# A change to a kernel

A Trainium2 kernel in Tile. Each change is traced through the code before it is run; then its result is given, and at the end why.

## The inputs

From the reference program:

~~~python
kernel_name = 'mk_conv_seq_d2_conv_nchw64_685f7f'
~~~

The reference program's inputs, by name, type and shape:

~~~text
x: float32 [32, 64, 56, 56]
L0_conv_W2: float32 [8, 8, 36]
L0_conv_b2: float32 [64]
L0_conv_W3: float32 [8, 8, 120]
L0_conv_b3: float32 [64]
L0_conv_beta2: float32 [1, 64, 1, 1]
L0_conv_beta3: float32 [1, 64, 1, 1]
L1_conv_w_inside: float32 [64, 64, 1, 1]
L1_conv_gamma1: float32 [64]
L1_conv_beta1: float32 [64]
L1_conv_mean1: float32 [64]
L1_conv_var1: float32 [64]
L1_conv_w_dw: float32 [64, 1, 3, 3]
L1_conv_gamma2: float32 [64]
L1_conv_beta2: float32 [64]
L1_conv_mean2: float32 [64]
L1_conv_var2: float32 [64]
~~~

## The kernel

This version passes the check below.

~~~python
from contextlib import ExitStack
import numpy as np
import concourse.bass as bass
import concourse.tile as tile
from concourse import mybir
from concourse._compat import with_exitstack
FP = mybir.dt.float32
AF = mybir.ActivationFunctionType
ALU = mybir.AluOpType
AX = mybir.AxisListType
PSUM = bass.MemoryType.PSUM
G = 8
CPG = 8
C = G * CPG
CRED = C // 2
H = W = 56
N = H * W
CH = 7 * W
NCH = N // CH
HALF = NCH // 2
QT = 128
NQ = N // QT
TAIL = N - NQ * QT
BANK = 512
QB = 32
QW = N // 4
NBL = -(-QW // QB)
CG = C + 1
PER = BANK // CG
NK = 3
AUX = (NBL - NK * PER) * CG
NPC = -(-N // (BANK - AUX))
PCH = -(-N // NPC)
PCS = [(p, min(PCH, N - p)) for p in range(0, N, PCH)]
NROT = 6
EXT = CPG + NROT - 1
GM = 3
EPS = 1e-5
CONV3_SCALE = 0.1
STEPS = [
    (0, [0, 2, 4, 5]),
    (1, [0, 2, 4, 1]),
    (2, [0, 2, 4, 5]),
    (3, [0, 2, 4, 1]),
    (4, []),
]
NSLOT = 4
NRND = 5
NPROD = sum(1 + len(bs) for _, bs in STEPS)
PERM = np.array([(h * 4 + gl) * CPG + i for h in range(2) for i in range(CPG) for gl in range(4)])
COLS = ["b2", "beta2_0", "b3", "beta3_0", "gamma2", "beta2", "mean2", "var2"]
ROWS = ["beta2_0", "beta3_0", "gamma1", "beta1", "mean1", "var1"]
@with_exitstack
def tile_poly_conv_attention(
    ctx: ExitStack,
    tc: tile.TileContext,
    x: bass.AP,
    wpoly: bass.AP,
    wi: bass.AP,
    wd: bass.AP,
    cols: bass.AP,
    rows: bass.AP,
    out: bass.AP,
):
    nc = tc.nc
    B = out.shape[0]
    NP = B // 2
    IT = 2 * NQ + 1
    before = {}
    def pin(i):
        i = getattr(i, "ins", i)
        if i.engine in before:
            tc.add_manual_dep(
                i,
                before[i.engine],
                mybir.DependencyInfo(mybir.DependencyClass.NoSync, mybir.DependencyReason.DATA),
                reason="order",
            )
        before[i.engine] = i.name
    class Pinned:
        def __init__(self, eng):
            self.eng = eng
        def __getattr__(self, op):
            f = getattr(self.eng, op)
            def call(*args, **kw):
                i = f(*args, **kw)
                pin(i)
                return i
            return call
    pe, dve, act, pool, sync = map(Pinned, (nc.tensor, nc.vector, nc.scalar, nc.gpsimd, nc.sync))
    const = ctx.enter_context(tc.tile_pool(name="const", bufs=1))
    xp = ctx.enter_context(tc.tile_pool(name="xp", bufs=2))
    prp = ctx.enter_context(tc.tile_pool(name="prp", bufs=8))
    yp = ctx.enter_context(tc.tile_pool(name="yp", bufs=1))
    thp = ctx.enter_context(tc.tile_pool(name="thp", bufs=1))
    ep = ctx.enter_context(tc.tile_pool(name="ep", bufs=5))
    rp = ctx.enter_context(tc.tile_pool(name="rp", bufs=1))
    sp = ctx.enter_context(tc.tile_pool(name="sp", bufs=5))
    ps = ctx.enter_context(tc.tile_pool(name="ps", bufs=1, space=PSUM))
    pa = ctx.enter_context(tc.tile_pool(name="pa", bufs=1, space=PSUM))
    px = ctx.enter_context(tc.tile_pool(name="px", bufs=1, space=PSUM))
    wq = const.tile([128, NRND, 2, 32], FP, name="wq")
    w4 = const.tile([128, 128], FP, name="w4")
    at = 0
    for s, (_, bs) in enumerate(STEPS):
        for h in range(2) if s < NSLOT else ():
            act.dma_start(
                out=wq[s::NSLOT, :, h, :],
                in_=wpoly[h * 32 : h * 32 + 32, at : at + NRND, h * 32 : h * 32 + 32],
            )
        if s == NSLOT:
            act.dma_start(out=w4, in_=wpoly[:, at, :])
        at += 1 + len(bs)
    colt = const.tile([128, len(COLS)], FP, name="colt")
    wdt = const.tile([128, 9], FP, name="wdt")
    wit = const.tile([128, C], FP, name="wit")
    rowt = const.tile([128, len(ROWS), C], FP, name="rowt")
    act.dma_start(out=rowt, in_=rows.partition_broadcast(128))
    for half in (0, C):
        act.dma_start(out=colt[half : half + C, :], in_=cols)
        act.dma_start(out=wdt[half : half + C, :], in_=wd)
        act.dma_start(out=wit[half : half + C, :], in_=wi)
    ax = px.tile([128, BANK], FP, name="ax")
    dve.memset(ax, 0.0)
    tt = const.tile([128, N], FP, name="tt")
    gq = const.tile([128, 2, NQ, 2, CG], FP, name="gq")
    gx = const.tile([128, 2, CG], FP, name="gx")
    pool.memset(gq[:, :, :, :, C:].rearrange("p a q j c -> p (a q j) c"), 1.0)
    pool.memset(gx[:, :, C:], 1.0)
    def col(name):
        return colt[:, COLS.index(name) : COLS.index(name) + 1]
    def row(name):
        return rowt[:, ROWS.index(name), :]
    def rsqrt_eps(name, var, n):
        v = const.tile([128, n], FP, name=f"v_{name}")
        dve.tensor_scalar(v, var, EPS, None, ALU.add)
        s = const.tile([128, n], FP, name=f"s_{name}")
        act.activation(s, v, AF.Sqrt)
        r = const.tile([128, n], FP, name=f"r_{name}")
        dve.reciprocal(r, s)
        h = const.tile([128, n], FP, name=f"h_{name}")
        dve.tensor_tensor(h, r, r, ALU.mult)
        dve.tensor_tensor(h, h, v, ALU.mult)
        dve.tensor_scalar(h, h, -0.5, 1.5, ALU.mult, ALU.add)
        dve.tensor_tensor(r, r, h, ALU.mult)
        return r
    b3row = const.tile([128, C], FP, name="b3row")
    dve.tensor_scalar(b3row, row("beta3_0"), CONV3_SCALE, None, ALU.mult)
    for k in range(NRND):
        by = row("beta2_0") if k == 0 else b3row
        w = wq[:, k, :, :].rearrange("p h o -> p (h o)")
        dve.tensor_tensor(w, w, by, ALU.mult)
    for half in (0, C):
        w = w4[:, half : half + C]
        dve.tensor_tensor(w, w, row("beta2_0"), ALU.mult)
    bias0 = const.tile([128, 1], FP, name="bias0")
    dve.tensor_tensor(bias0, col("b3"), col("beta3_0"), ALU.mult)
    dve.tensor_scalar(bias0, bias0, CONV3_SCALE, None, ALU.mult)
    t0 = const.tile([128, 1], FP, name="t0")
    dve.tensor_tensor(t0, col("b2"), col("beta2_0"), ALU.mult)
    dve.tensor_tensor(bias0, bias0, t0, ALU.add)
    s1 = rsqrt_eps("bn1", row("var1"), C)
    dve.tensor_tensor(s1, s1, row("gamma1"), ALU.mult)
    dve.tensor_tensor(wit, wit, s1, ALU.mult)
    bias1 = const.tile([128, C], FP, name="bias1")
    dve.tensor_tensor(bias1, row("mean1"), s1, ALU.mult)
    dve.tensor_tensor(bias1, row("beta1"), bias1, ALU.subtract)
    bias1r = const.tile([128, GM, C], FP, name="bias1r")
    for k in range(GM):
        dve.tensor_copy(bias1r[:, k, :], bias1)
    s2 = rsqrt_eps("bn2", col("var2"), 1)
    dve.tensor_tensor(s2, s2, col("gamma2"), ALU.mult)
    dve.tensor_scalar(wdt, wdt, s2, W / H, ALU.mult, ALU.mult)
    bias2 = const.tile([128, 1], FP, name="bias2")
    dve.tensor_tensor(bias2, col("mean2"), s2, ALU.mult)
    dve.tensor_tensor(bias2, col("beta2"), bias2, ALU.subtract)
    yt = yp.tile([128, 2, N], FP, name="y")
    ys = [yt[:, p, :] for p in range(2)]
    prods = {}
    NB = 8
    BR = H // NB
    stored = set()
    LOADS = {
        "0": [(0, 1, 0, 0)],
        "a": [(0, 1, 0, 1)],
        "2": [(0, 1, 2, 0)],
        "4": [(0, 1, 4, 0)],
        "b": [(0, 2, 5, 0), (1, 2, 1, 0)],
    }
    ROOM = {"q": 8, "pr": 17, "xc": 2}
    taken = dict.fromkeys(ROOM, 0)
    def products(n, c, ks, eng):
        p0, w = PCS[c]
        ident = f"{n}_{c}_{ks[0]}"
        def load(name, k):
            t = xp.tile(
                [128, PCH], FP, name=f"x{name}_{ident}_{k}",
                tag="x0" if name == "0" else "xs", bufs=5 if name == "0" else 8,
            )
            for s0, every, d, grow in LOADS[name]:
                src = bass.AP(
                    x.tensor,
                    ((4 * n + k) * EXT + d) * 4 * N + p0,
                    [[N, 32], [grow * 4 * N, NSLOT // every], [1, w]],
                )
                sync.dma_start(out=t[s0::every, :w] if every > 1 else t[:, :w], in_=src)
            return t[:, :w]
        x0 = {}
        rounds = [{}]
        both = []
        prods[n, c, ks] = rounds, both
        yield "q", len(ks)
        for k in ks:
            x0[k] = load("0", k)
            xa = load("a", k)
            q = prp.tile([128, PCH], FP, name=f"q_{ident}_{k}", tag="q", bufs=ROOM["q"])[:, :w]
            eng.tensor_tensor(q, x0[k], xa, ALU.mult)
            rounds[0][k] = q
        for r, of in enumerate(("0", "2", "4", "b")):
            rounds.append({})
            yield "pr", len(ks)
            for k in ks:
                xr = x0[k] if of == "0" else load(of, k)
                p = prp.tile([128, PCH], FP, name=f"p_{ident}_{k}_{r}", tag="pr", bufs=ROOM["pr"])[:, :w]
                eng.tensor_tensor(p, rounds[0][k], xr, ALU.mult)
                rounds[-1][k] = p
        at = slice(ks[0] * 32, ks[-1] * 32 + 32)
        yield "xc", 1
        yield "pr", 1
        for d in (0, 4):
            t = xp.tile([128, PCH], FP, name=f"xc{d}_{ident}", tag=f"xc{d}", bufs=ROOM["xc"])
            for k in ks:
                src = bass.AP(x.tensor, ((4 * n + k) * EXT + d) * 4 * N + p0, [[N, 32], [1, w]])
                sync.dma_start(out=t[k * 32 : k * 32 + 32, :w], in_=src)
            both.append(t[at, :w])
        p4 = prp.tile([128, PCH], FP, name=f"p4_{ident}", tag="pr", bufs=ROOM["pr"])[at, :w]
        eng.tensor_tensor(p4, both[0], both[1], ALU.mult)
        rounds.append({k: p4 for k in ks})
    feeds = []
    def advance():
        while feeds:
            gen, need = feeds[0]
            if need is None:
                need = next(gen, False)
                if need is False:
                    feeds.pop(0)
                    continue
            feeds[0] = gen, need
            tag, m = need
            if taken[tag] + m > ROOM[tag]:
                return
            taken[tag] += m
            feeds[0] = gen, None
    def feed(n, c, ks, eng):
        feeds.append((products(n, c, ks, eng), None))
    def clear():
        dve.memset(ax[:, AUX:], 0.0)
    def poly(n, c, ks, rs):
        p0, w = PCS[c]
        rounds = prods[n, c, ks][0]
        at = slice(ks[0] * 32, ks[-1] * 32 + 32)
        for r in rs:
            for k in ks:
                pe.matmul(
                    out=ax[k * 32 : k * 32 + 32, AUX : AUX + w],
                    lhsT=wq[:, r, k % 2, :] if r < NRND else w4[at, k * 32 : k * 32 + 32],
                    rhs=rounds[r][k],
                    start=False,
                    stop=(r == NRND),
                    skip_group_check=True,
                )
            taken["pr" if r else "q"] -= 1 if r == NRND else len(ks)
    def poly_out(n, c, ks):
        p0, w = PCS[c]
        at = slice(ks[0] * 32, ks[-1] * 32 + 32)
        assert all((n - 2, b) in stored for b in range(NB) if n > 1 and b * BR * W < p0 + w)
        xc = prods.pop((n, c, ks))[1][0]
        taken["xc"] -= 1
        dve.scalar_tensor_tensor(
            ys[n % 2][at, p0 : p0 + w], ax[at, AUX : AUX + w], bias0[at], xc, ALU.add, ALU.add
        )
    ths = {}
    def load_theta(b):
        y = ys[b // 2 % 2]
        p0 = (b % 2) * C
        th = thp.tile([128, N], FP, name=f"th_{b}", tag=f"th{b % 2}")
        for r in range(4):
            sync.dma_start(out=th[r * 32 : r * 32 + 32, :], in_=y[p0 : p0 + CRED, :])
        ths[b] = th
    def g_in(n, qs, j):
        y = ys[n % 2]
        kr = slice(j * C, j * C + C)
        for i, q in enumerate(qs):
            pr = slice(0, 128) if q < NQ else kr
            pe.matmul(
                out=ax[pr, AUX + i * C : AUX + i * C + C],
                lhsT=y[kr, q * QT : min(N, q * QT + QT)],
                rhs=wit[kr, :],
                start=False,
                stop=True,
                skip_group_check=True,
            )
    def g_out(n, qs, j):
        if qs[0] < NQ:
            m = len(qs)
            dst = gq[:, n % 2, qs[0] : qs[0] + m, j, :C]
            src = ax[:, AUX : AUX + m * C].rearrange("p (q c) -> p q c", c=C)
            by = bias1r[:, :m, :]
        else:
            at = slice(j * C, j * C + C)
            dst, src, by = gx[at, n % 2, :C], ax[at, AUX : AUX + C], bias1[at, :]
        dve.tensor_tensor(dst, src, by, ALU.add)
        dve.tensor_scalar(dst, dst, 0.0, 6.0, ALU.max, ALU.min)
    def tile_at(t):
        n, r = divmod(t, IT)
        return n, (0 if r < NQ else 2 if r == NQ else 1), r % (NQ + 1)
    es = {}
    stats = {}
    avs = {}
    def scores(t, half):
        n, kind, q = tile_at(t)
        if half == 0:
            es[t] = ep.tile([128, N], FP, name=f"e_{t}", tag="e")
            mx = sp.tile([128, 2], FP, name=f"mx_{t}", tag="mx")
            nm = sp.tile([128, 1], FP, name=f"nm_{t}", tag="nm")
            z = sp.tile([128, 1], FP, name=f"z_{t}", tag="z")
            rz = sp.tile([128, 1], FP, name=f"rz_{t}", tag="rz")
            stats[t] = mx, nm, z, rz
        p = ps.tile([128, HALF, BANK], FP, name=f"ps_{t}_{half}", tag="ps")
        for j in range(HALF):
            r = j * 32
            c = half * HALF + j
            for i in (0, 1) if kind == 2 else (kind,):
                th = ths[2 * n + i][r : r + CRED, :]
                o0, k0, m = (i * C, NQ * QT, TAIL) if kind == 2 else (0, q * QT, QT)
                pe.matmul(
                    out=p[o0 : o0 + m, j, :CH],
                    lhsT=th[:, k0 : k0 + m],
                    rhs=th[:, bass.ts(c, CH)],
                    start=True,
                    stop=True,
                )
        e = es[t][:, half * HALF * CH : (half + 1) * HALF * CH]
        dve.tensor_scalar(
            e.rearrange("p (j c) -> p j c", c=CH), p[:, :, :CH], 1.0, None, ALU.mult, ALU.max,
            accum_out=stats[t][0][:, half : half + 1],
        )
    def first_softmax(t):
        mx, nm, z, _ = stats[t]
        dve.tensor_reduce(nm, mx, AX.X, ALU.max, negate=True)
        act.activation(es[t], es[t], AF.Exp, bias=nm, scale=1.0, accum_out=z)
    def second_softmax(t):
        _, _, z, rz = stats.pop(t)
        dve.reciprocal(rz, z)
        act.activation(es[t], es[t], AF.Exp, scale=rz)
    def block(av, i):
        if i < NK * PER:
            return av[:, i // PER, i % PER * CG : (i % PER + 1) * CG]
        return ax[:, (i - NK * PER) * CG : (i - NK * PER + 1) * CG]
    def attend(t, b, part):
        n, kind, q = tile_at(t)
        e = es[t]
        rows_ = slice((b % 2) * C, (b % 2) * C + C) if kind == 2 else slice(0, 128)
        g = gx[rows_, n % 2, :] if kind == 2 else gq[:, n % 2, q, kind, :]
        first = kind == b % 2 == 0 and q == 0 or kind == 2 and b % 2 == 1
        last = kind == 2 and b % 2 == 0 or kind == b % 2 == 1 and q == NQ - 1
        if first and part == 0:
            avs[b] = pa.tile([128, NK, BANK], FP, name=f"av_{b}", tag="av")
        for i in range(0, 2 * PER) if part == 0 else range(2 * PER, NBL):
            o = block(avs[b], i)
            for j in range(4):
                q0 = j * QW + min(i * QB, QW - QB)
                pe.matmul(
                    out=o[j * 32 : j * 32 + 32, :],
                    lhsT=e[rows_, q0 : q0 + QB],
                    rhs=g,
                    start=first and i < NK * PER and i % PER == 0,
                    stop=last,
                    skip_group_check=True,
                )
    nums = {}
    def take(b, k):
        if k == 0:
            nums[b] = rp.tile([128, 2, NBL, QB], FP, name=f"num_{b}", tag="num")
        i0, i1 = k * PER, min(NBL, (k + 1) * PER)
        src = avs[b][:, k, :] if k < NK else ax
        src = src[:, : (i1 - i0) * CG].rearrange("p (i c) -> p i c", c=CG)
        rd = sp.tile([128, PER, 1], FP, name=f"rd_{b}_{k}", tag="rd")[:, : i1 - i0, :]
        dve.reciprocal(rd, src[:, :, C:])
        dve.tensor_tensor(
            nums[b][:, :, i0:i1, :],
            src[:, :, :C].rearrange("p i (h c) -> p h i c", h=2),
            rd.unsqueeze(1).to_broadcast([128, 2, i1 - i0, QB]),
            ALU.mult,
        )
        if k == NK:
            dve.memset(ax[:, :AUX], 0.0)
            del avs[b]
    def turn(b, h):
        if h == 0:
            tr = rp.tile([128, 2, QW], FP, name=f"tr_{b}", tag="tr")
            nums[b] = nums[b], tr
        num, tr = nums[b]
        dve.transpose(
            tr[:, h, : QW - QW % QB], num[:, h, : NBL - 1, :].rearrange("p i c -> p (i c)")
        )
        dve.transpose(tr[:, h, QW - QB :], num[:, h, NBL - 1, :])
    def place(b):
        _, tr = nums.pop(b)
        for h in range(2):
            o0 = (b % 2) * C + h * 32
            for j in range(4):
                sync.dma_start(
                    out=tt[o0 : o0 + 32, bass.ts(j, QW)], in_=tr[j * 32 : j * 32 + 32, h, :]
                )
    TAPS = [(4, 1, 1)] + [(k, *divmod(k, 3)) for k in range(9) if k != 4]
    def conv_step(n, i):
        b, i = divmod(i, 9)
        k, dy, dx = TAPS[i]
        y = ys[n % 2]
        blk = y[:, bass.ts(b, BR * W)]
        if i == 0:
            dve.tensor_scalar(blk, blk, bias2, None, ALU.add)
        r0, r1 = max(b * BR, 1 - dy), min(b * BR + BR, H + 1 - dy)
        x0, x1 = max(0, 1 - dx), min(W, W + 1 - dx)
        yr = y.rearrange("p (r w) -> p r w", w=W)[:, r0:r1, x0:x1]
        tr = tt.rearrange("p (r w) -> p r w", w=W)
        dve.scalar_tensor_tensor(
            yr,
            tr[:, r0 + dy - 1 : r1 + dy - 1, x0 + dx - 1 : x1 + dx - 1],
            wdt[:, k : k + 1],
            yr,
            ALU.mult,
            ALU.add,
        )
        if i == 8:
            stored.add((n, b))
            sync.dma_start(
                out=out[2 * n : 2 * n + 2].rearrange("b c n -> (b c) n")[:, bass.ts(b, BR * W)],
                in_=blk,
            )
    beside = {}
    def put(t, at, what):
        beside.setdefault((t, at), []).append(what)
    def run(t, at):
        for f in beside.pop((t, at), []):
            f()
    LAG = 3
    ALL, ONE, TWO = (0, 1, 2, 3), (0, 1), (2, 3)
    last = NP * IT
    def unit(hs, todo, out_):
        def go():
            todo()
            if out_ is not None:
                out_()
                clear()
        put(hs // 2, f"aux{hs % 2}", go)
    def poly_unit(n, c, ks, slots):
        per = (NRND + 1) // len(slots)
        for i, hs in enumerate(slots):
            rs = range(i * per, i * per + per)
            unit(
                hs,
                lambda rs=rs: poly(n, c, ks, rs),
                (lambda: poly_out(n, c, ks)) if i == len(slots) - 1 else None,
            )
    def g_unit(n, qs, j, hs):
        unit(hs, lambda: g_in(n, qs, j), lambda: g_out(n, qs, j))
    GS = [list(range(q, min(q + GM, NQ))) for q in range(0, NQ, GM)] + [[NQ]]
    def ready(qs):
        end = min(N, (qs[-1] + 1) * QT)
        return next(c for c, (p, w) in enumerate(PCS) if p + w >= end)
    put(-1, "aux0", lambda: [feed(0, c, ONE, dve) for c in range(NPC)])
    for c in range(NPC):
        for r in range(NRND + 1):
            put(-1, "aux0", advance)
            put(-1, "aux0", lambda c=c, r=r: poly(0, c, ONE, [r]))
        put(-1, "aux0", advance)
        put(-1, "aux0", lambda c=c: poly_out(0, c, ONE))
        put(-1, "aux0", clear)
        if c == NPC - 1:
            put(-1, "aux0", lambda: load_theta(0))
        for qs in GS:
            if ready(qs) == c:
                g_unit(0, qs, 0, -2)
    put(0, "feed", lambda: [feed(0, c, TWO, pool) for c in range(NPC)])
    for c in range(NPC):
        poly_unit(0, c, TWO, [2 * c + 2, 2 * c + 3])
    put(NPC + 1, "loads", lambda: load_theta(1))
    for i, qs in enumerate(GS):
        g_unit(0, qs, 1, 2 * NPC + 2 + i)
    for n in range(NP):
        base = n * IT
        if n:
            put(base + 2, "loads", lambda n=n: load_theta(2 * n + 1))
        if n + 1 < NP:
            todo = []
            for c in range(NPC):
                todo += [(c, i) for i in range(3)]
                todo += [(qs, j) for qs in GS for j in range(2) if ready(qs) == c]
            hs0 = 2 * base + (2 * NPC + 2 + len(GS) if n == 0 else 20)
            hs1 = 2 * (base + IT) - 3
            at = [hs0 + i * (hs1 - hs0) // (len(todo) - 1) for i in range(len(todo))]
            slots = {}
            for what, hs in zip(todo, at):
                if isinstance(what[0], int):
                    slots.setdefault(what[0], []).append(hs)
            for what, hs in zip(todo, at):
                if isinstance(what[0], list):
                    g_unit(n + 1, *what, hs)
                elif what[1] == 0:
                    poly_unit(n + 1, what[0], ALL, slots[what[0]])
            put(slots[NPC - 1][-1] // 2 + 1, "loads", lambda n=n: load_theta(2 * n + 2))
            put(
                base + (NPC if n == 0 else 3), "feed",
                lambda n=n: [feed(n + 1, c, ALL, pool) for c in range(NPC)],
            )
        for b, end in ((2 * n, base + NQ), (2 * n + 1, base + IT - 1)):
            t = end + LAG
            put(t + 2, "gap0", lambda b=b: turn(b, 0))
            put(t + 2, "gap1", lambda b=b: turn(b, 1))
            put(t + 3 if b % 2 else base + 43, "loads", lambda b=b: place(b))
        t = base + IT + LAG + 4
        for i in range(9 * NB):
            k = i // 3 if i < 27 else 9 + (i - 27) // 2
            put(t + k, "gap1" if (i % 3 == 2 if i < 27 else i % 2 == 0) else "gap0",
                lambda n=n, i=i: conv_step(n, i))
    run(-1, "aux0")
    t = 0
    while t < last + LAG or beside:
        u = t - LAG
        new, old = t < last, 0 <= u < last
        todo = []
        if old:
            n, kind, q = tile_at(u)
            todo = [2 * n, 2 * n + 1] if kind == 2 else [2 * n + kind]
        run(t, "loads")
        run(t, "feed")
        advance()
        if new:
            scores(t, 0)
        run(t, "gap0")
        if old:
            attend(u, todo[0], 0)
        run(t, "aux0")
        if new:
            scores(t, 1)
            first_softmax(t)
        if 0 <= t - 1 < last:
            second_softmax(t - 1)
        run(t, "gap1")
        if old:
            attend(u, todo[0], 1)
        run(t, "aux1")
        if old and (kind == 2 or kind == 1 and q == NQ - 1):
            for k in range(NK + 1):
                if kind == 2 or k < 2:
                    take(todo[0], k)
                else:
                    put(t + 1, "gap0", lambda b=todo[0], k=k: take(b, k))
        if len(todo) == 2:
            attend(u, todo[1], 0)
            attend(u, todo[1], 1)
        if old:
            del es[u]
        t += 1
def _poly_weights(w2, w3):
    i2, j2 = np.triu_indices(CPG)
    at2 = {ij: k for k, ij in enumerate(zip(i2.tolist(), j2.tolist()))}
    t3 = [(i, j, k) for i in range(CPG) for j in range(i, CPG) for k in range(j, CPG)]
    at3 = {ijk: k for k, ijk in enumerate(t3)}
    wts = np.zeros((2, 2, CPG, 4, NPROD, 2, 2, CPG, 4), np.float32)
    seen = set()
    p = 0
    def place(w, at, p, offsets):
        for i in range(CPG):
            m = tuple(sorted((i + o) % CPG for o in offsets))
            if m in seen:
                continue
            seen.add(m)
            for img in range(2):
                for g in range(G):
                    h, gl = divmod(g, 4)
                    wts[img, h, i, gl, p, img, h, :, gl] = w[g, :, at[m]]
    for a, bs in STEPS:
        place(w2, at2, p, (0, a))
        for k, b in enumerate(bs):
            place(w3, at3, p + 1 + k, (0, a, b))
        p += 1 + len(bs)
    assert len(seen) == len(at2) + len(at3)
    return wts.reshape(128, NPROD, 128)
def kernel(**inputs):
    import concourse.bacc as _bacc
    from concourse.bass_utils import run_bass_kernel_spmd as _run
    a = {k: np.asarray(v) for k, v in inputs.items()}
    B = a["x"].shape[0]
    xg = a["x"].reshape(B, 2, 4, CPG, N).transpose(0, 1, 3, 2, 4)
    xg = np.concatenate([xg, xg[:, :, : EXT - CPG]], axis=2).reshape(B, 2, EXT * 4, N)
    vec = {
        "b2": a["L0_conv_b2"],
        "b3": a["L0_conv_b3"],
        "beta2_0": a["L0_conv_beta2"].reshape(C),
        "beta3_0": a["L0_conv_beta3"].reshape(C),
        **{k: a[f"L1_conv_{k}"] for k in ("gamma1", "beta1", "mean1", "var1")},
        **{k: a[f"L1_conv_{k}"] for k in ("gamma2", "beta2", "mean2", "var2")},
    }
    vec = {k: v[PERM] for k, v in vec.items()}
    arrays = {
        "x": xg,
        "wpoly": _poly_weights(a["L0_conv_W2"], a["L0_conv_W3"]),
        "wi": a["L1_conv_w_inside"].reshape(C, C)[PERM][:, PERM].T,
        "wd": a["L1_conv_w_dw"].reshape(C, 9)[PERM],
        "cols": np.stack([vec[k] for k in COLS], axis=1),
        "rows": np.stack([vec[k] for k in ROWS], axis=0),
    }
    arrays = {f"in_{k}_dram": np.ascontiguousarray(v) for k, v in arrays.items()}
    nc = _bacc.Bacc("TRN2", target_bir_lowering=False, num_devices=1)
    args = [
        nc.dram_tensor(k, v.shape, mybir.dt.from_np(v.dtype), kind="ExternalInput").ap()
        for k, v in arrays.items()
    ]
    args.append(nc.dram_tensor("out_0_dram", (B, C, N), FP, kind="ExternalOutput").ap())
    with tile.TileContext(nc) as tc:
        tile_poly_conv_attention(tc, *args)
    r = _run(nc, [arrays], core_ids=[0])
    got = r.results[0]["out_0_dram"]
    res = np.empty_like(got)
    res[:, PERM] = got
    return res.reshape(B, C, H, W)
~~~

## The check

Each version is built for the chip and then run in the instruction-level simulator with its race detector on. The run must end, and the outputs must be finite and agree with the reference within bounds. A version can fail by a data race, a semaphore race, a deadlock, NaN or inf, wrong values, a read of memory that it has not written, or a refusal by the build. The simulator fills memory that was never written with NaN and refuses most reads of bytes that still belong to an earlier tile. Tile gives a tile its slot at its first write; tiles of one tag take their slots in the order in which the code first writes them, while other ready work may be reordered; a deadlock over slots is found when the kernel is built.

## Change 1, to the kernel above

~~~diff
--- before.py
+++ after.py
@@ -93,7 +93,7 @@
     prp = ctx.enter_context(tc.tile_pool(name="prp", bufs=8))
     yp = ctx.enter_context(tc.tile_pool(name="yp", bufs=1))
     thp = ctx.enter_context(tc.tile_pool(name="thp", bufs=1))
-    ep = ctx.enter_context(tc.tile_pool(name="ep", bufs=5))
+    ep = ctx.enter_context(tc.tile_pool(name="ep", bufs=4))
     rp = ctx.enter_context(tc.tile_pool(name="rp", bufs=1))
     sp = ctx.enter_context(tc.tile_pool(name="sp", bufs=5))
     ps = ctx.enter_context(tc.tile_pool(name="ps", bufs=1, space=PSUM))
@@ -113,14 +113,24 @@
         at += 1 + len(bs)
     colt = const.tile([128, len(COLS)], FP, name="colt")
     wdt = const.tile([128, 9], FP, name="wdt")
-    wit = const.tile([128, C], FP, name="wit")
+    wit = const.tile([128, 2, C], FP, name="wit")
+    dve.memset(wit, 0.0)
     rowt = const.tile([128, len(ROWS), C], FP, name="rowt")
     act.dma_start(out=rowt, in_=rows.partition_broadcast(128))
     for half in (0, C):
         act.dma_start(out=colt[half : half + C, :], in_=cols)
         act.dma_start(out=wdt[half : half + C, :], in_=wd)
-        act.dma_start(out=wit[half : half + C, :], in_=wi)
+        act.dma_start(out=wit[half : half + C, half // C, :], in_=wi)
     ax = px.tile([128, BANK], FP, name="ax")
+    for k in range(2):
+        pe.matmul(
+            out=ax[:, k * 256 : k * 256 + 256],
+            lhsT=w4,
+            rhs=wq.rearrange("p k h o -> p (k h o)")[:, :256],
+            start=(k == 0),
+            stop=True,
+            skip_group_check=True,
+        )
     dve.memset(ax, 0.0)
     tt = const.tile([128, N], FP, name="tt")
     gq = const.tile([128, 2, NQ, 2, CG], FP, name="gq")
@@ -161,7 +171,8 @@
     dve.tensor_tensor(bias0, bias0, t0, ALU.add)
     s1 = rsqrt_eps("bn1", row("var1"), C)
     dve.tensor_tensor(s1, s1, row("gamma1"), ALU.mult)
-    dve.tensor_tensor(wit, wit, s1, ALU.mult)
+    for j in range(2):
+        dve.tensor_tensor(wit[:, j, :], wit[:, j, :], s1, ALU.mult)
     bias1 = const.tile([128, C], FP, name="bias1")
     dve.tensor_tensor(bias1, row("mean1"), s1, ALU.mult)
     dve.tensor_tensor(bias1, row("beta1"), bias1, ALU.subtract)
@@ -176,6 +187,7 @@
     dve.tensor_tensor(bias2, col("beta2"), bias2, ALU.subtract)
     yt = yp.tile([128, 2, N], FP, name="y")
     ys = [yt[:, p, :] for p in range(2)]
+    pool.memset(ys[0][C:, :], 0.0)
     prods = {}
     NB = 8
     BR = H // NB
@@ -187,7 +199,7 @@
         "4": [(0, 1, 4, 0)],
         "b": [(0, 2, 5, 0), (1, 2, 1, 0)],
     }
-    ROOM = {"q": 8, "pr": 17, "xc": 2}
+    ROOM = {"q": 8, "pr": 20, "xc": 2}
     taken = dict.fromkeys(ROOM, 0)
     def products(n, c, ks, eng):
         p0, w = PCS[c]
@@ -195,7 +207,7 @@
         def load(name, k):
             t = xp.tile(
                 [128, PCH], FP, name=f"x{name}_{ident}_{k}",
-                tag="x0" if name == "0" else "xs", bufs=5 if name == "0" else 8,
+                tag="x0" if name == "0" else "xs", bufs=7 if name == "0" else 13,
             )
             for s0, every, d, grow in LOADS[name]:
                 src = bass.AP(
@@ -227,12 +239,15 @@
         at = slice(ks[0] * 32, ks[-1] * 32 + 32)
         yield "xc", 1
         yield "pr", 1
-        for d in (0, 4):
-            t = xp.tile([128, PCH], FP, name=f"xc{d}_{ident}", tag=f"xc{d}", bufs=ROOM["xc"])
-            for k in ks:
-                src = bass.AP(x.tensor, ((4 * n + k) * EXT + d) * 4 * N + p0, [[N, 32], [1, w]])
-                sync.dma_start(out=t[k * 32 : k * 32 + 32, :w], in_=src)
-            both.append(t[at, :w])
+        t = xp.tile([128, 2, PCH], FP, name=f"xc_{ident}", tag="xc", bufs=ROOM["xc"])
+        for d in range(2):
+            src = bass.AP(
+                x.tensor,
+                ((4 * n + ks[0]) * EXT + 4 * d) * 4 * N + p0,
+                [[EXT * 4 * N, len(ks)], [N, 32], [1, w]],
+            )
+            sync.dma_start(out=t[at, d, :w], in_=src)
+        both += [t[at, 0, :w], t[at, 1, :w]]
         p4 = prp.tile([128, PCH], FP, name=f"p4_{ident}", tag="pr", bufs=ROOM["pr"])[at, :w]
         eng.tensor_tensor(p4, both[0], both[1], ALU.mult)
         rounds.append({k: p4 for k in ks})
@@ -253,31 +268,42 @@
             feeds[0] = gen, None
     def feed(n, c, ks, eng):
         feeds.append((products(n, c, ks, eng), None))
-    def clear():
-        dve.memset(ax[:, AUX:], 0.0)
-    def poly(n, c, ks, rs):
+    FOR_POLY, FOR_G = range(2)
+    def prepare(what):
+        if what == FOR_POLY:
+            dve.memset(ax[:, AUX:], 0.0)
+        if what == FOR_G:
+            dve.tensor_copy(
+                ax[:, AUX : AUX + GM * C].rearrange("p (q c) -> p q c", c=C), bias1r
+            )
+    def poly(n, c, ks, rs, acc=None):
         p0, w = PCS[c]
         rounds = prods[n, c, ks][0]
+        own = acc is not None
+        if not own:
+            acc = ax[:, AUX:]
         at = slice(ks[0] * 32, ks[-1] * 32 + 32)
         for r in rs:
             for k in ks:
                 pe.matmul(
-                    out=ax[k * 32 : k * 32 + 32, AUX : AUX + w],
+                    out=acc[k * 32 : k * 32 + 32, :w],
                     lhsT=wq[:, r, k % 2, :] if r < NRND else w4[at, k * 32 : k * 32 + 32],
                     rhs=rounds[r][k],
-                    start=False,
+                    start=own and r == 0,
                     stop=(r == NRND),
                     skip_group_check=True,
                 )
             taken["pr" if r else "q"] -= 1 if r == NRND else len(ks)
-    def poly_out(n, c, ks):
+    def poly_out(n, c, ks, acc=None):
+        if acc is None:
+            acc = ax[:, AUX:]
         p0, w = PCS[c]
         at = slice(ks[0] * 32, ks[-1] * 32 + 32)
         assert all((n - 2, b) in stored for b in range(NB) if n > 1 and b * BR * W < p0 + w)
         xc = prods.pop((n, c, ks))[1][0]
         taken["xc"] -= 1
         dve.scalar_tensor_tensor(
-            ys[n % 2][at, p0 : p0 + w], ax[at, AUX : AUX + w], bias0[at], xc, ALU.add, ALU.add
+            ys[n % 2][at, p0 : p0 + w], acc[at, :w], bias0[at], xc, ALU.add, ALU.add
         )
     ths = {}
     def load_theta(b):
@@ -289,28 +315,26 @@
         ths[b] = th
     def g_in(n, qs, j):
         y = ys[n % 2]
-        kr = slice(j * C, j * C + C)
         for i, q in enumerate(qs):
-            pr = slice(0, 128) if q < NQ else kr
-            pe.matmul(
-                out=ax[pr, AUX + i * C : AUX + i * C + C],
-                lhsT=y[kr, q * QT : min(N, q * QT + QT)],
-                rhs=wit[kr, :],
-                start=False,
-                stop=True,
-                skip_group_check=True,
-            )
+            for k in range(4) if q < NQ else (2 * j, 2 * j + 1):
+                p0 = q * QT + (k if q < NQ else k - 2 * j) * 32
+                pe.matmul(
+                    out=ax[k * 32 : k * 32 + 32, AUX + i * C : AUX + i * C + C],
+                    lhsT=y[:, p0 : p0 + 32],
+                    rhs=wit[:, j, :],
+                    start=False,
+                    stop=True,
+                    skip_group_check=True,
+                )
     def g_out(n, qs, j):
         if qs[0] < NQ:
             m = len(qs)
             dst = gq[:, n % 2, qs[0] : qs[0] + m, j, :C]
             src = ax[:, AUX : AUX + m * C].rearrange("p (q c) -> p q c", c=C)
-            by = bias1r[:, :m, :]
         else:
             at = slice(j * C, j * C + C)
-            dst, src, by = gx[at, n % 2, :C], ax[at, AUX : AUX + C], bias1[at, :]
-        dve.tensor_tensor(dst, src, by, ALU.add)
-        dve.tensor_scalar(dst, dst, 0.0, 6.0, ALU.max, ALU.min)
+            dst, src = gx[at, n % 2, :C], ax[at, AUX : AUX + C]
+        dve.tensor_scalar(dst, src, 0.0, 6.0, ALU.max, ALU.min)
     def tile_at(t):
         n, r = divmod(t, IT)
         return n, (0 if r < NQ else 2 if r == NQ else 1), r % (NQ + 1)
@@ -448,41 +472,66 @@
     LAG = 3
     ALL, ONE, TWO = (0, 1, 2, 3), (0, 1), (2, 3)
     last = NP * IT
-    def unit(hs, todo, out_):
-        def go():
-            todo()
-            if out_ is not None:
-                out_()
-                clear()
-        put(hs // 2, f"aux{hs % 2}", go)
+    units = []
+    def unit(hs, what, todo, out_):
+        units.append((hs, what, todo, out_))
+    def place_units():
+        units.sort(key=lambda u: u[0])
+        for i, (hs, what, todo, out_) in enumerate(units):
+            then = units[i + 1][1] if i + 1 < len(units) else None
+            def go(todo=todo, out_=out_, then=then):
+                todo()
+                if out_ is not None:
+                    out_()
+                    prepare(then)
+            put(hs // 2, f"aux{hs % 2}", go)
     def poly_unit(n, c, ks, slots):
         per = (NRND + 1) // len(slots)
         for i, hs in enumerate(slots):
             rs = range(i * per, i * per + per)
             unit(
                 hs,
+                FOR_POLY,
                 lambda rs=rs: poly(n, c, ks, rs),
                 (lambda: poly_out(n, c, ks)) if i == len(slots) - 1 else None,
             )
     def g_unit(n, qs, j, hs):
-        unit(hs, lambda: g_in(n, qs, j), lambda: g_out(n, qs, j))
+        unit(hs, FOR_G, lambda: g_in(n, qs, j), lambda: g_out(n, qs, j))
     GS = [list(range(q, min(q + GM, NQ))) for q in range(0, NQ, GM)] + [[NQ]]
     def ready(qs):
         end = min(N, (qs[-1] + 1) * QT)
         return next(c for c, (p, w) in enumerate(PCS) if p + w >= end)
     put(-1, "aux0", lambda: [feed(0, c, ONE, dve) for c in range(NPC)])
-    for c in range(NPC):
+    put(-1, "aux0", lambda: prepare(FOR_G))
+    banks = {}
+    def bank(c):
+        k, r = divmod(c, HALF + NK)
+        if r == 0:
+            t = ps.tile([128, HALF, BANK], FP, name=f"pp_{k}", tag="ps")
+            banks.update({k * (HALF + NK) + i: t[:, i, :] for i in range(HALF)})
+        if r == HALF:
+            t = pa.tile([128, NK, BANK], FP, name=f"pq_{k}", tag="av")
+            banks.update({k * (HALF + NK) + HALF + i: t[:, i, :] for i in range(NK)})
+        return banks[c]
+    def first_poly(c):
+        acc = bank(c)
         for r in range(NRND + 1):
-            put(-1, "aux0", advance)
-            put(-1, "aux0", lambda c=c, r=r: poly(0, c, ONE, [r]))
-        put(-1, "aux0", advance)
-        put(-1, "aux0", lambda c=c: poly_out(0, c, ONE))
-        put(-1, "aux0", clear)
-        if c == NPC - 1:
-            put(-1, "aux0", lambda: load_theta(0))
+            advance()
+            poly(0, c, ONE, [r], acc)
+        advance()
+        poly_out(0, c, ONE, acc)
+    def first_g(c):
         for qs in GS:
             if ready(qs) == c:
-                g_unit(0, qs, 0, -2)
+                g_in(0, qs, 0)
+                g_out(0, qs, 0)
+                prepare(FOR_G if qs[0] < NQ else FOR_POLY)
+    for c in range(NPC):
+        put(-1, "aux0", lambda c=c: first_poly(c))
+        if c:
+            put(-1, "aux0", lambda c=c: first_g(c - 1))
+    put(-1, "aux0", lambda: load_theta(0))
+    put(-1, "aux0", lambda: first_g(NPC - 1))
     put(0, "feed", lambda: [feed(0, c, TWO, pool) for c in range(NPC)])
     for c in range(NPC):
         poly_unit(0, c, TWO, [2 * c + 2, 2 * c + 3])
@@ -525,6 +574,7 @@
             k = i // 3 if i < 27 else 9 + (i - 27) // 2
             put(t + k, "gap1" if (i % 3 == 2 if i < 27 else i % 2 == 0) else "gap0",
                 lambda n=n, i=i: conv_step(n, i))
+    place_units()
     run(-1, "aux0")
     t = 0
     while t < last + LAG or beside:
~~~

### Trace

1. Hunks in order.
- `ep` bufs 5→4 (tag `e`).
- `wit` [128,64]→[128,2,64], memset, then half DMAs.
- Two matmuls write all of `ax` before its memset.
- `wit` scaled per j.
- `pool.memset(ys[0][C:, :], 0.0)`.
- ROOM pr 17→20; x0 bufs 5→7; xs 8→13.
- Tags `xc0`/`xc4` become one `xc`, with one DMA per d.
- `clear` becomes `prepare`; `poly`/`poly_out` take `acc`.
- `g_in` uses K=128, M=32; `g_out` drops the bias add.
- Units are collected and sorted by `place_units`. The first phase uses banks from tags `ps` and `av`.

2. Constants: N=3136, NQ=24, QW=784, NBL=25, CG=65, PER=7, AUX=4·65=260, NPC=13, PCH=242, last w=232, IT=49, GS has 9 groups.

3. Space, bytes per partition. const: 1280+512+32+36+512+1536+12544+24960+520+1024+16+256+8+256+768+4=44264. x0 6776, xs 12584, xc 3872, q 7744, pr 19360, y 25088, th 25088, e 50176, num 6400, tr 6272, sp about 800. Total about 208424. The Trainium skill's SBUF page gives about 208 KiB, so by this sum about 4,400 remain. The old total by the same sum is 208424+12544−1936−4840−2904−256=211032, so the new one is smaller. PSUM is still 4+3+1=8 banks.

4. Is `e` with 4 slots too few? At trip t, `scores(t,0)` first writes e_t while t−1, t−2 and t−3 are live, which makes four. e_{t-4} was last read by `attend(u, ...)` of trip t−1, traced earlier, including the second `attend` of a kind 2 trip. At t=4, e_0's readers ran in trip 3. On PE the pinned order puts those attends before trip t's scores, so no cycle forms.

5. Warm-up matmuls. `wq` flattened has 320 columns, of which `[:256]` is used; `w4` is [128,128]. wq is filled by `wq[s::NSLOT, :, h, :]` for s 0..3, h 0..1, which is every partition and column; w4 is filled at s=4. Matmul k=0 has start=True, clears the bank's bits and sets columns 0..255. k=1 has start=False and finds clear bits in 256..511, so it overwrites and sets them. All bits are then set on all quadrants. The DVE memset follows and leaves bits alone (the Trainium skill, PSUM page). The later scaling of wq waits for these reads through tile dependencies.

6. Seeding needs those bits to stay set. Which later start=True could hit `ax`? In `attend`, start needs `i < NK * PER`, and those blocks live in `av`. `poly` starts only when `own`, with acc from tags `ps`/`av`. `g_in` has start=False. The page's warning against nonzero seeds concerns clear or unknown bits; step 5 makes them known, so bias plus product accumulates.

7. `wit`: memset covers [128,2,64]; the DMAs write partitions 0..63 of j=0 and 64..127 of j=1, with the zeros kept elsewhere. s1 scales both. So `lhsT=y[:, ...]`, `rhs=wit[:, j, :]` adds zero times the other half. Is that half ever NaN? For n=0, j=0 it is partitions 64..127 of ys[0], which the pool memset wrote. For n=0, j=1 the units sit at hs 28..36, after the TWO units at 2..27. For n≥1, `poly_unit(..., ALL, ...)` writes all 128 partitions of a piece before any g with `ready(qs) == c`. Zero times finite is zero, so this closes.

8. `g_in` indices: q=0 gives p0 0,32,64,96 to partitions 0,32,64,96; q=23 ends at 3072. Tail j=1: k=2,3, p0=3072,3104, output partitions 64..127, ending at 3136. `g_out` reads `ax[at]` with at=64..127, which matches. Output starts are multiples of 32, M=32 and K=128 are legal. The width is 260+192=452 ≤ 512.

9. Does each unit find the right seed? First phase: `prepare(FOR_G)`, then each `first_g` leaves FOR_G until the tail group (qs[0]=24), which leaves FOR_POLY. Group 7 (end 3072) and the tail are both ready at c=12, in that order. The first unit is poly at hs=2. For n=0's successor, todo has 39+18=57 entries from hs 37 to 95, step 58/56>1; for later n it is 75/56. So the hs are distinct, the three parts of one poly are adjacent, and no g falls inside. Sorted neighbours therefore equal execution order, as aux0 precedes aux1. Multi-part polys prepare only at the last part. The last unit gets `then=None`, and nothing reads afterwards. The columns below AUX stay zeroed by `take`.

10. First phase banks: c=0..3 on pp_0, 4..6 on pq_0, 7..10 on pp_1, 11..12 on pq_1. pp_1's first write at c=7 needs pp_0 released; its last reader `poly_out` of c=3 is earlier. pq_1 at c=11 is likewise after c=6. ps_0_0 and av_0 follow. `start=own and r == 0` for k=0 and k=1 clears quadrants 0 and 1 separately, so neither loses its sum; the rounds 1..5 accumulate. DVE reads one bank while PE fills another; same-bank pairs are serialised by dependencies. Later scores use start=True, and attend starts at i=0,7,14, so stale bits do no harm.

11. `load_theta(0)` comes after `first_poly(12)`, so y[0:32] is complete. `first_g(c-1)` runs after `first_poly(c)`; its columns were written by piece c−1 or earlier.

12. xc DMA: source [[EXT·4N, len],[N,32],[1,w]] against 2 or 4 times 32 partitions. Partition kk·32+i gets ((4n+ks0+kk)·EXT+4d)·4N+i·N+p0; d=0,1 gives the old offsets 0 and 4. The destination's partition is its dim 0 only, so no later dim steps partitions. Does the 3-D source fit a 2-D destination? `load` likewise pairs [32,4,w] with `t[:, :w]`, in the same flattened order. Both halves of t are written before p4 and `poly_out` read them.

13. Rooms: does poly ever index a round not yet traced? For ONE: q 2, pr 9 per piece; c=0 and c=1 take 18, c=2's first round 20, and the next waits. c=2's xc waits for `poly_out(0)`, and the advance in `first_poly(1)` frees it. For ALL: when piece c's last two rounds remain, pr held is 5, plus 12 = 17; the fourth round waits one trip, before its use. Tag bufs equal ROOM for pr. x0 needs 4 live of 7; xs tiles are read at once. Every release is traced before the reuse it permits, so pinned orders cannot cross.

14. `prepare`'s `tensor_copy` into PSUM is fp32 with bias1r [128,3,64] built earlier. `dve.tensor_scalar(dst, src, 0.0, 6.0, ...)` has one PSUM input. The Pool memset touches only SBUF. The DVE memset of wit precedes the ACT DMAs into it; no wait runs the other way.

15. Weighing: no fault followed through. The riskiest new access is the nonzero bias seed in `ax`, with start=False matmuls on top; the two warm-up matmuls covering columns 0..511 close it. Next is the K=128 read of y, closed by `pool.memset(ys[0][C:, :], 0.0)`. The forecast is a pass.

Verdict before the run: it passes the check (chance of passing: 91 in 100).

### Result

The version passed the check.

## Why change 1 passed

A near version read memory that it had not written, or went out of bounds:

~~~text
RuntimeError: Attempt to read data for sbuf tensor y_170 (id: 29) accessed memory that's partially uninitialized
~~~

From that version to this one:

~~~diff
--- before.py
+++ after.py
@@ -123,4 +123,13 @@
         act.dma_start(out=wit[half : half + C, half // C, :], in_=wi)
     ax = px.tile([128, BANK], FP, name="ax")
+    for k in range(2):
+        pe.matmul(
+            out=ax[:, k * 256 : k * 256 + 256],
+            lhsT=w4,
+            rhs=wq.rearrange("p k h o -> p (k h o)")[:, :256],
+            start=(k == 0),
+            stop=True,
+            skip_group_check=True,
+        )
     dve.memset(ax, 0.0)
     tt = const.tile([128, N], FP, name="tt")
@@ -179,4 +188,5 @@
     yt = yp.tile([128, 2, N], FP, name="y")
     ys = [yt[:, p, :] for p in range(2)]
+    pool.memset(ys[0][C:, :], 0.0)
     prods = {}
     NB = 8
~~~

The place where this could most easily have broken is `g_in`. Its matmul now takes `lhsT=y[:, p0 : p0 + 32]`, all 128 partitions, while `first_g` for image 0 runs when only partitions 0..63 of `ys[0]` have been computed (`ONE`). The zero half of `wit` cancels finite values, but it does not make an unwritten read legal, and NaN times zero is NaN.

`pool.memset(ys[0][C:, :], 0.0)` writes partitions 64..127 first. The near version lacks that line, and its message names tensor `y_170` as "partially uninitialized". The instruction is not named; the first `g_in` is the likely one. In the kernel before change 1, `y[kr, ...]` read only the computed half. The deciding rule is the check's ban on reading unwritten memory, confirmed by the message.

A second place is the bias seed in `ax`. By the Trainium skill's PSUM page, a `start=False` matmul adds only where the written bit is set. The two warm-up matmuls set the bits on columns 0..511, and no later `start=True` targets `ax`. The near version lacks them as well, but its message says nothing about them. What their absence alone would do is not run. The earlier kernel seeded with 0, which is safe either way.

The trace in hindsight. The forecast was right. Step 7 decided it: it asked whether the other half of `y` could be unwritten and closed this with the Pool memset, the line behind the near version's message. Steps 5 and 6 closed the bias seed. Recounted: about 208424 bytes against about 208 KiB, PCH 242 with last width 232, 57 entries from 37 to 95, and a `pr` need of 17 plus 4 against 20. The pass settles the build's doubts about space, slots and the room counters of steps 3, 4 and 13. It does not settle the seed's behaviour on a chip, which rests on the skill page.

To carry over. When a matmul is widened to all partitions with zero weights masking one half, check that the masked half of the other operand has been written before the first such read. When a zero PSUM seed becomes a bias, check that an earlier matmul set the written bits of every seeded column and that nothing clears them.
